# A change to a kernel

A Trainium2 kernel in raw Bass. Each change is traced through the code before it is run; then its result is given, and at the end why.

## The inputs

The reference program's inputs, by name, type and shape:

~~~text
x: float32 [2, 1024, 2048]
ctx_4096: float32 [2, 2048, 2048]
L0_xattn_x1_scale: float32 [1]
L0_xattn_x1_zp: float32 [1]
L0_xattn_x2_scale: float32 [1]
L0_xattn_x2_zp: float32 [1]
L0_ffn_weight_q3: int8 [131072, 12]
L0_ffn_weight_norm: float32 [131072, 1]
L0_ffn_bias: float32 [2048]
~~~

## The kernel

This version passes the check below. Parts that the changes do not touch are left out, as marked.

~~~python
import concourse.bass as bass
from concourse import mybir
from contextlib import ExitStack
P = 128
B, M, D = 2, 1024, 2048
N = 512
NC = D // N
T = D // P
RT = M // P
NT = B * RT
I = 4
G = NT // I
H1 = B * NC * RT // I
GROUP = 32
BYTES = D * 3 // 8
BP = BYTES // P
EPS = 1e-5
RSQRT_SEED = float(0x5F3759DF)
ROUND = 12582912.0
NEWTON = 3
XL = 7 + 3 * NEWTON
COLS = 32
# ... lines 23 to 29 stand in the diff
                                mybir.dt.int16, mybir.dt.uint8)
    ALU = mybir.AluOpType
    ACT = mybir.ActivationFunctionType
    AX = mybir.AxisListType
    x_rows = x.rearrange("b m n -> (b m) n")
    out_rows = out.rearrange("b m n -> (b m) n")
    x1_rows = nc.dram_tensor("x1_scratch", [NT * P, D], fp32, kind="Internal").ap()
    stack = ExitStack()
    with stack:
# ... lines 39 to 44 left out
        def u1T_rows(b, r, half):
            rows_ = W[:, NC - 1 - b].rearrange("p a t n -> p (a t n)")
            if half is None:
                return rows_[:, bass.ds(r * D, D)]
            return rows_[:, bass.ds(r * D + half * (D // 2), D // 2)]
# ... lines 50 to 54 left out
        full = sb("full", [P, D], fp32)
        quant = full[:, :].bitcast(i16)
        ctx_q = quant[:, 0:D]
        x_q = quant[:, D:2 * D]
        rows = sb("rows", [P, 2, D], fp16)
        full_h = full[:, :].bitcast(fp16).rearrange("p (a n) -> p a n", a=2)
        def y_parts(g, i):
            return full_h[:, :] if isinstance(g, int) and g == 0 and i % 2 == 1 else rows[:, :]
        def y_part(g, i, part):
            return y_parts(g, i)[:, part].rearrange("p (t q) -> p t q", t=T)
        def by_slice(row):
            return row.rearrange("p (q t) -> p t q", t=T)
        resid = sb("resid", [P, I, N], fp32)
        misc = sb("misc", [P, D], fp32)
# ... lines 69 to 73 left out
        norms_all = scratch[:, 0:2 * N]
        wtmp = scratch[:, 2 * N:5 * N]
        y_in = [full[:, :], scratch[:, 0:D]]
        wf = wtmp[:, 0:2 * N].rearrange("p (a n) -> p a n", a=2)
        codes = wf.bitcast(i32)
# ... lines 79 to 88 left out
        def raw(c):
            area = scratch[:, 0:2 * N] if c < 2 else spare[:, stage_at[c]:stage_at[c] + 2 * N]
            return (area.bitcast(u8)[:, 0:NC * BYTES].rearrange("p (o k) -> p o k", o=NC),
                    area[:, 3 * D // 8:D // 2].rearrange("p (o k) -> p o k", o=NC))
# ... lines 93 to 107 left out
        inv1, inv2, c1, c2, d1, d2, s12, d1c, s12d2, kd1, amax, gmax, wexp, wscale = (
# ... lines 109 to 126 left out
        normsall_loaded = sem("normsall_loaded")
        ctx_loaded = [sem(f"ctx_loaded{j}") for j in range(4)]
# ... lines 129 to 131 left out
        stored = [sem(f"stored{i}") for i in range(I)]
# ... lines 133 to 143 left out
        amax_ready = sem("amax_ready")
        wscale_link = sem("wscale_link")
        ctx_rounded = sem("ctx_rounded")
        u2_ready = sem("u2_ready")
# ... lines 148 to 158 left out
        x_rounded = sem("x_rounded")
# ... lines 160 to 165 left out
        acc_ready = sem("acc_ready")
        resid_ready = sem("resid_ready")
        tile_done = sem("tile_done")
# ... lines 169 to 180 left out
        word_link = sem("word_link")
        code_link = sem("code_link")
        wf_ready = sem("wf_ready")
        wh_ready = sem("wh_ready")
        wl_ready = sem("wl_ready")
        block = stack.enter_context(nc.Block())
        def tiles_before(h, i):
            return I * h + i + 1
# ... lines 189 to 195 stand in the diff
            def load_y0(i):
                if i == 0:
                    sp.wait_ge(acc_ready, RT * NC)
                    for n in range(I):
                        sp.wait_ge(stored[n], 16 * (RT - 1))
                sp.dma_start(y0_in[:, i], x1_rows[i * P:(i + 1) * P, :]).then_inc(y0_loaded[i], 16)
            def load_x1(g, i):
                y = g * I + i
                if isinstance(g, int) and g == 1 and i < 2:
# ... lines 205 to 208 left out
            def load_weights(c):
                if c == 0:
                    sp.wait_ge(amax_ready, 1)
                elif c == 1:
                    sp.wait_ge(code_link, 16)
                elif c == 2:
# ... lines 215 to 221 left out
            wn_chunks = wn.rearrange("g b -> (g b)").rearrange("(o p k) -> p o k", p=P, k=D // GROUP)
            for n, v in ((0, s1), (1, z1)):
                sp.dma_start(par[:, n:n + 1], v.partition_broadcast(P)).then_inc(par_loaded, 16)
            def first_x(m):
                if m >= 4:
                    sp.wait_ge(x_rounded, m - 3)
                left = 0
                if m < 2:
                    left = D // 2
                    sp.dma_start(x_in[:, m, 0:left], x_rows[m * P:(m + 1) * P, 0:left]).then_inc(x_left[m], 16)
                sp.dma_start(x_in[:, m % 4, left:D], x_rows[m * P:(m + 1) * P, left:D]).then_inc(x_loaded[m % 4], 16)
            def first_ctx(v, slot):
                if v >= 4:
                    sp.wait_ge(ctx_rounded, v - 3)
                src = ctx[0, v % 4 * 4 * P:(v % 4 + 1) * 4 * P, v // 4 * N:(v // 4 + 1) * N]
                sp.dma_start(ctx_in[:, slot].rearrange("p (t n) -> p t n", t=4),
                             src.rearrange("(t p) n -> p t n", p=P)).then_inc(ctx_loaded[slot], 16)
            for pair in range(2):
                for m in (2 * pair, 2 * pair + 1):
# ... lines 241 to 255 stand in the diff
                    if i % 2 == 1 and 2 * NC - 1 <= h <= 2 * NC + 1 and 0 <= 2 * (h - 2 * NC) + i // 2 + 1 < I:
                        load_y0(2 * (h - 2 * NC) + i // 2 + 1)
                    if i == I - 1 and h == H1 - 3:
                        load_weights(1)
                    if i == 0 and h == H1 - 1:
                        sp.wait_ge(bytesT_done, 2)
                        sp.dma_start(bias_0, bias[0:N].partition_broadcast(P)).then_inc(bias0_loaded, 16)
            sp.wait_ge(acc_ready, I * H1)
# ... lines 264 to 267 left out
            def load_resid2(n):
# ... lines 269 to 272 left out
                sp.wait_ge(stored[k % I], 16 * (k // I))
                sp.dma_start(resid[:, k % I], x1_rows[y * P:(y + 1) * P, c * N:(c + 1) * N]).then_inc(
                    resid_loaded[k % I], 16)
            def store_out(n):
                y, c = OUT_TILES[n]
                k = I * H1 + n
                sp.wait_ge(tile_done, k + 1)
                sp.dma_start(out_rows[y * P:(y + 1) * P, c * N:(c + 1) * N], resid[:, k % I]).then_inc(
                    stored[k % I], 16)
            for n in range(I - 1):
                load_resid2(n)
            for n, (y, c) in enumerate(OUT_TILES):
# ... lines 285 to 301 left out
            for i in range(I):
                sp.wait_ge(stored[i], 16 * (H1 + G * NC))
        @block.gpsimd
        def _(pool):
# ... lines 306 to 312 left out
            pool.wait_ge(amax_ready, 1)
            pool.partition_all_reduce(gmax, amax, P, bass.bass_isa.ReduceOp.max).then_inc(gmax_ready, 1)
            def save_x1(y, src):
                pool.dma_start(x1_rows[y * P:(y + 1) * P, :], src).then_inc(x1_saved[y % I], 16)
            def load_half(q):
# ... lines 318 to 320 left out
                pool.dma_start(x_half[:, a], x_rows[i * P:(i + 1) * P, a * D // 2:(a + 1) * D // 2]).then_inc(half_loaded[a], 16)
# ... lines 322 to 324 left out
            for i in range(I):
                pool.wait_ge(y0_loaded[i], 16)
                for c in range(NC):
                    a, k = c // 2, c % 2
                    pool.wait_ge(half_loaded[a], 16 * (i + 1))
                    part = y0_in[:, i, c * N:(c + 1) * N]
                    pool.tensor_tensor(part, part, x_half[:, a, k * N:(k + 1) * N], ALU.add).then_inc(x_added, 1)
# ... lines 332 to 343 left out
            for y in range(I, NT):
# ... lines 345 to 347 left out
                    q = (y - I) * NC + c
                    pool.wait_ge(piece_loaded[q % 2], 16 * (q // 2 + 1))
                    pool.tensor_tensor(y_row[:, c * N:(c + 1) * N], y_row[:, c * N:(c + 1) * N], x_piece[q % 2],
                                       ALU.add).then_inc(x_added, 1)
                    if q + 2 < (NT - I) * NC:
                        load_piece(q + 2)
                pool.wait_ge(x_added, (y + 1) * NC)
# ... lines 355 to 363 stand in the diff
                              src.rearrange("(t p) n -> p t n", p=P)).then_inc(ctx_loaded[slot], 16)
            def load_x(pair, a):
                slot = 2 * (pair % 2) + a
# ... lines 367 to 379 stand in the diff
                m, slot = pair * 2 + a, 2 * (pair % 2) + a
                act.wait_ge(x_loaded[slot], 16 * (pair // 2 + 1))
                act.wait_ge(xstat_link, pair * XL + XL)
                if not (isinstance(m, int) and m == 0):
                    act.wait_ge(u1_ready, m)
                act.activation(x_q, x_in[:, slot], ACT.Relu, bias=small[:, 6, slot:slot + 1],
                               scale=small[:, 5, slot:slot + 1]).then_inc(x_rounded, 1)
                if load is not None:
                    act.wait_ge(x_rounded, m + 1)
                    load_x(load, a)
            def transposed_x(pair, slot, b):
                m = pair * 2 + slot
                for a in range(2):
                    act.wait_ge(u1T_done, m * 2 + (a + 1))
                    act.activation(u1T_rows(b, m - RT * b, a), tp[a][:, :], ACT.Copy).then_inc(u1T_ready, 1)
            def transposed_left(m):
                act.wait_ge(u1T_done, m * 2 + 1)
                act.activation(u1T_rows(0, m, 0), tp[0][:, :], ACT.Copy).then_inc(u1T_ready, 2)
            def shift_rows(s):
                act.wait_ge(colsum_done, s + 1)
                act.activation(shift, psC[:, :], ACT.Copy, scale=d1c)
                act.activation(shift_f, psC[:, :], ACT.Copy, scale=d1c).then_inc(shift_high, 1)
# ... lines 402 to 408 stand in the diff
                act.wait_ge(bytesT_done, c + 1)
                act.wait_ge(wscale_link, 5)
                if c == 2:
                    act.wait_ge(yl_ready, I)
                elif c > 0:
                    act.wait_ge(wl_ready, UNITS * (c - c // 2))
                act.activation(scaled_of(c), psC[:, :], ACT.Copy, scale=wscale).then_inc(scaled_ready, 1)
                for w, (bank, half) in enumerate(((tpB, 0), (tpW, 1))):
# ... lines 417 to 421 left out
            def y_high(g, i):
                y = g * I + i
                if isinstance(g, int) and g == 0:
# ... lines 425 to 429 left out
                if isinstance(g, int) and g == 0:
# ... lines 431 to 433 left out
                if not (isinstance(g, int) and g == 0):
                    act.wait_ge(yT_ready, y * 16)
                elif y >= 2:
                    act.wait_ge(yT_ready, y * 16 - 16)
                elif y == 0:
                    act.wait_ge(u1T_done, 2 * NT)
                else:
                    act.wait_ge(u2_ready, 4 * B * NC)
                act.activation(y_part(g, i, 0), by_slice(src), ACT.Identity, bias=small[:, 6, i:i + 1],
                               scale=small[:, 5, i:i + 1]).then_inc(yh_ready, 1)
            def transpose_y(g, i):
                y = g * I + i
                act.wait_ge(yl_ready, y + 1)
                if not (isinstance(y, int) and y == 0):
                    act.wait_ge(yT_ready, y * 16)
# ... lines 449 to 458 stand in the diff
            act.activation(warm, par[:, 0:1], ACT.Relu)
            act.wait_ge(inv_ready, 2)
            round_ctx(0, 0)
            round_x(0, 0, None)
            round_ctx(0, 1)
            round_x(0, 1, None)
            transposed_x(0, 0, 0)
            round_ctx(1, 0)
            transposed_left(1)
            round_x(1, 0, None)
            round_ctx(1, 1)
            transposed_left(2)
            act.wait_ge(drv_ready, 1)
            shift_rows(0)
# ... lines 473 to 493 stand in the diff
                    def ctx_step(a):
                        round_ctx(h + 2, a)
                        if isinstance(j, int) and h + 3 >= 2 * B * NC:
                            return
                        act.wait_ge(ctx_rounded, h * 2 + (a + 5))
                        if isinstance(j, int):
                            load_ctx(2 * (h + 3) + a)
                        else:
                            (b0, c0), (b1, c1) = (((s + n) // NC, (s + n) % NC) for n in (1, 2))
                            row, nrow = b0 * D + (2 + a) * 4 * P, b1 * D + a * 4 * P
                            load_ctx_at(2 + a, j * (nrow - row) + row, j * ((c1 - c0) * N) + c0 * N)
# ... lines 505 to 524 stand in the diff
            shift_rows(B * NC - 1)
            y_high(0, 1)
            spread_shift(B * NC - 1)
            act.wait_ge(ctx_rounded, 4 * B * NC)
            transpose_y(0, 0)
            y_high(0, 2)
# ... lines 531 to 534 left out
            def later_tiles():
                for y in range(I, NT):
                    y_high(y // I, y % I)
                    if y < 2 * I:
                        act.wait_ge(acc_ready, I * (H1 + NC - 1) + y - I + 1)
                    else:
                        act.wait_ge(acc_ready, I * (H1 + NC) + (y - 2 * I) * NC + NC)
# ... lines 542 to 547 left out
            act.wait_ge(acc_ready, I * H1)
# ... lines 549 to 554 left out
        def _(dve):
# ... lines 556 to 567 left out
            def x_partial(pair, a, chunks=range(NC)):
                slot = 2 * (pair % 2) + a
                if pair == 0 and chunks[-1] < NC // 2:
                    dve.wait_ge(x_left[slot], 16)
                else:
                    dve.wait_ge(x_loaded[slot], 16 * (pair // 2 + 1))
                for c in chunks:
                    last = nc.vector.bn_stats(bn_x[:, a, c, :], x_in[:, slot, c * N:(c + 1) * N])
                if a == 1 and chunks[-1] == NC - 1:
                    last.then_inc(xstat_link, 1)
            def x_scale(pair):
                base = pair * XL
                cols = slice(2 * (pair % 2), 2 * (pair % 2) + 2)
                if pair >= 2:
                    dve.wait_ge(x_rounded, pair * 2 - 2)
                dve.wait_ge(xstat_link, base + 1)
                nc.vector.memset(small[:, 4, :], EPS)
                for a in range(2):
                    last = nc.vector.bn_aggr(mv_x[:, a, :], bn_x[:, a].rearrange("p c k -> p (c k)"))
                last.then_inc(xstat_link, 1)
                dve.wait_ge(xstat_link, base + 2)
                TT(small[:, 0, cols], mv_x[:, :, 1], small[:, 4, cols], ALU.add).then_inc(xstat_link, 1)
                dve.wait_ge(xstat_link, base + 3)
                rsqrt(cols, xstat_link, base + 3)
                TS(small[:, 5, cols], small[:, 1, cols], inv1, None, ALU.mult).then_inc(xstat_link, 1)
                dve.wait_ge(xstat_link, base + (5 + 3 * NEWTON))
                TT(small[:, 3, cols], mv_x[:, :, 0], small[:, 5, cols], ALU.mult).then_inc(xstat_link, 1)
                dve.wait_ge(xstat_link, base + (6 + 3 * NEWTON))
                TS(small[:, 6, cols], small[:, 3, cols], -1.0, par[:, 1:2], ALU.mult, ALU.add).then_inc(xstat_link, 1)
# ... lines 597 to 599 left out
            def take_x(pair, slot):
                m = pair * 2 + slot
                dve.wait_ge(x_rounded, m + 1)
                if not (isinstance(m, int) and m < 2):
                    dve.wait_ge(u1T_done, m * 2 - 2)
                TS(rows[:, slot], x_q, 255.0, c1, ALU.min, ALU.subtract).then_inc(u1_ready, 1)
# ... lines 606 to 612 stand in the diff
                dve.wait_ge(shift_high, s + 1)
                if s == 0:
                    dve.wait_ge(low_rows_ready, 1)
                STT(shift, shift, low_rows, shift_f, ALU.mult, ALU.subtract).then_inc(shift_ready, 1)
            def row_sums(b):
                dve.wait_ge(rowsum_done, RT * (b + 1))
# ... lines 619 to 628 stand in the diff
                for c in range(NC):
                    last = nc.vector.bn_stats(bn_1[:, i, c, :], src[:, c * N:(c + 1) * N])
                if last_one:
                    last.then_inc(ystat_link, 1)
            def y_scale(tiles, base):
                cols = slice(tiles[0], tiles[-1] + 1)
# ... lines 635 to 651 left out
            def take_y(g, i):
# ... lines 653 to 655 left out
                src = y0_in[:, i] if isinstance(g, int) and g == 0 else y_in[i % 2]
# ... lines 657 to 668 left out
            def weights_in(c):
# ... lines 670 to 673 left out
                nc.vector.tensor_copy(
                    norms_2[:, :, :].rearrange("p o (k two) -> p (o k) two", two=2),
                    norms_in.rearrange("p o k -> p (o k)").unsqueeze(2).to_broadcast(
                        [P, NC * D // GROUP, 2])).then_inc(norms2_ready, 1)
# ... lines 678 to 681 left out
            def weights_words(c):
                words = words_of(c)
                for w, (mid, low) in enumerate(((tpA[:, N:2 * N], tpA[:, 0:N]), (tpW[:, 0:N], tpB[:, N:2 * N]))):
                    dve.wait_ge(top_ready, c * 2 + 2)
                    wordf = words[:, w].bitcast(fp32)
                    STT(wordf, mid, 256.0, wordf, ALU.mult, ALU.add).then_inc(word_link, 1)
                    dve.wait_ge(word_link, c * 4 + (2 * w + 1))
                    STT(words[:, w], low, 1.0, wordf, ALU.mult, ALU.add).then_inc(word_link, 1)
            def weights_unit(n, c, word):
                words, scaled = words_of(0), scaled_of(0)
                dve.wait_ge(word_link, c * 4 + 4)
                if not (isinstance(n, int) and n == 0):
                    dve.wait_ge(wl_ready, n)
                    dve.wait_ge(code_link, n * 2)
                TS(codes[:, 0], words[:, word], 7, None, ALU.bitwise_and)
                TS(codes[:, 1], words[:, word], 3, 7, ALU.logical_shift_right, ALU.bitwise_and).then_inc(code_link, 1)
                dve.wait_ge(code_link, n * 2 + 1)
                TS(words[:, word], words[:, word], 6, None, ALU.logical_shift_right).then_inc(code_link, 1)
                dve.wait_ge(scaled_ready, c + 1)
                STT(wf, codes, -3.5, scaled.unsqueeze(1).to_broadcast([P, 2, N]), ALU.add, ALU.mult).then_inc(wf_ready, 1)
            def weights_low(n, c, t, src):
                dve.wait_ge(wh_ready, n + 1)
                TT(W[:, c, 1, bass.ds(t, 2), :], src, W[:, c, 0, bass.ds(t, 2), :], ALU.subtract).then_inc(wl_ready, 1)
# ... lines 705 to 725 left out
            x_partial(0, 0, range(0, 1))
# ... lines 727 to 729 left out
            x_partial(0, 0, range(1, 2))
# ... lines 731 to 733 left out
            x_partial(0, 0, range(2, 3))
# ... lines 735 to 737 left out
            x_partial(0, 0, range(3, 4))
            dve.wait_ge(drv_link, 4)
            TS(kd1, d1, float(D), None, ALU.mult)
            TT(s12d2, s12, d2, ALU.mult)
            TS(d1c, d1, -1.0 / COPIES, None, ALU.mult).then_inc(drv_ready, 1)
            x_partial(0, 1, range(0, 2))
            x_partial(0, 1, range(2, 4))
            dve.wait_ge(inv_ready, 2)
            x_scale(0)
            dve.wait_ge(drv_ready, 1)
            dve.wait_ge(const_set, 3)
            nc.vector.tensor_reduce(out=low_rows, in_=ident_f[:, :].rearrange("p (g k) -> p g k", k=COLS)[:, :, COPIES:COLS],
                                    axis=AX.XY, op=ALU.add).then_inc(low_rows_ready, 1)
            take_ctx(0, 0, 0, 0)
            take_x(0, 0)
            x_partial(1, 0, range(0, 2))
            take_ctx(0, 1, 0, 1)
            x_partial(1, 0, range(2, 4))
            take_x(0, 1)
            x_partial(1, 1)
            x_scale(1)
# ... lines 759 to 831 stand in the diff
                        finish_x1(h, 0, s)
                        if s <= NC:
                            y_tiles = ()
                        elif s == NC + 1:
                            y_tiles = (j,)
                        else:
                            y_tiles = (2, 3) if j == 0 else ()
                        for i in y_tiles:
                            dve.wait_ge(x_added, (i + 1) * NC)
                            y_partial(y0_in[:, i], i, i == I - 1)
# ... lines 842 to 850 stand in the diff
                        if j == 0:
                            take_y(0, 0)
                            finish_x1(h, 0, s)
                            finish_x1(h, 1, s)
                            take_y(0, 1)
                            finish_x1(h, 2, s)
                            weights_in(1)
                            finish_x1(h, 3, s)
                        else:
                            finish_x1(h, 0, s)
                            finish_x1(h, 1, s)
# ... lines 862 to 878 stand in the diff
            dve.wait_ge(bias0_loaded, 16)
            def residual(h, i, n, bias_part):
                dve.wait_ge(resid_loaded[i], (h - H1) * 16 + 16)
                STT(resid[:, i], resid[:, i], rowadd[:, bass.ds(n, 1)], bias_part,
                    ALU.add, ALU.add).then_inc(resid_ready, 1)
            def finish_out(h, i):
                dve.wait_ge(resid_ready, (h - H1) * I + (i + 1))
                dve.wait_ge(acc_ready, h * I + (i + 1))
                STT(resid[:, i], acc[i][:, :], wexp, resid[:, i], ALU.mult, ALU.add).then_inc(tile_done, 1)
# ... lines 888 to 897 left out
            def chunk_step(c):
# ... lines 899 to 905 left out
                for u in range(UNITS):
                    weights_unit2(w, u)
                    if u > 0:
                        weights_low(w * UNITS + u - 1, w, 2 * (u - 1), unit_buffers(w)[1][:, (u - 1) % 2])
# ... lines 910 to 917 left out
                weights_low(w * UNITS + UNITS - 1, w, 2 * (UNITS - 1), unit_buffers(w)[1][:, 1])
# ... lines 919 to 935 left out
        def _(pe):
            def transpose_x(pair, slot):
                m = pair * 2 + slot
                pe.wait_ge(u1_ready, m + 1)
                for a in range(2):
                    if a == 1 and 2 <= m <= 4:
                        pe.wait_ge(u1T_low, m - 1)
                    elif m > 0:
                        pe.wait_ge(u1T_ready, m * 2 + (a - 1))
                    for t in range(T // 2):
                        k = a * T // 2 + t
                        last = nc.tensor.transpose(tp[a][:, t * P:(t + 1) * P],
                                                   rows[:, slot, k * P:(k + 1) * P], ident_h[:, :])
                    last.then_inc(u1T_done, 1)
# ... lines 950 to 962 left out
            def sum_slices(s, q0, q1):
                if s > 0:
                    pe.wait_ge(spread_ready, s)
                for t in range(4 * q0, 4 * q1):
                    g = t % (P // COLS)
                    last = nc.tensor.matmul(psC[g * COLS:(g + 1) * COLS, :], ones_h[:, 0:COLS], u2[:, s % 2, t, :],
                                            start=(t < P // COLS), stop=(t >= T - P // COLS))
                if q1 == 4:
                    last.then_inc(colsum_done, 1)
            def slices1(i, s, r, ts):
                for t in ts:
                    last = nc.tensor.matmul(acc[i][:, :], u1T_rows(s // NC, r, None)[:, t * P:(t + 1) * P],
                                            u2[:, s % 2, t, :], start=(t == 0), stop=(t == T - 1))
                if ts[-1] == T - 1:
                    last.then_inc(acc_ready, 1)
            def sum_rows(s, r):
                b = s // NC
                for t in range(T):
                    last = nc.tensor.matmul(sums[:, bass.ds(RT * b + r, 1)], u1T_rows(b, r, None)[:, t * P:(t + 1) * P],
                                            ones_h[:, 0:1], start=(t == 0), stop=(t == T - 1))
                last.then_inc(rowsum_done, 1)
            def spread_columns(s):
                pe.wait_ge(shift_ready, s + 1)
                nc.tensor.matmul(psC[:, :], ones_h[:, :], shift, start=True, stop=True).then_inc(spread_done, 1)
            def product1(h, i, s, j):
                b = s // NC
                if s % NC == 0:
                    pe.wait_ge(u1T_ready, (j * I + (RT * b + i + 1)) * 2)
                    if s == 0 and j == 0:
                        pe.wait_ge(u1T_low, i)
                if not (isinstance(h, int) and h == 0):
                    pe.wait_ge(tile_done, h * I + (i + 1 - I))
# ... lines 995 to 1001 stand in the diff
                for t in range(T):
                    yh, yl = yT[:, i, 0, t, :], yT[:, i, 1, t, :]
                    wh, wl = W[:, c, 0, t, :], W[:, c, 1, t, :]
                    nc.tensor.matmul(acc[bank][:, :], yh, wh, start=(t == 0), stop=False)
                    nc.tensor.matmul(acc[bank][:, :], yh, wl, start=False, stop=False)
                    last = nc.tensor.matmul(acc[bank][:, :], yl, wh, start=False, stop=(t == T - 1))
                last.then_inc(acc_ready, 1)
# ... lines 1009 to 1011 left out
            for q in range(4):
                if q == 3:
                    transpose_x(1, 0)
                pe.wait_ge(u2_ready, q + 1)
                sum_slices(0, q, q + 1)
                for i in range(2):
                    if q == 0:
                        pe.wait_ge(u1T_ready, 2 * i + 2)
                        if i == 1:
                            pe.wait_ge(u1T_low, 1)
                    slices1(i, 0, i, range(4 * q, 4 * q + 4))
            sum_rows(0, 0)
            product1(0, 2, 0, 0)
            transpose_x(1, 1)
# ... lines 1026 to 1044 stand in the diff
                        if s == WPREP - 1 and j == 1 and i == I - 1:
                            pe.wait_ge(spread_ready, WPREP)
                            pe.wait_ge(u1T_ready, 2 * NT)
                            pe.wait_ge(rowsum_ready, 1)
                            transpose_weights(0)
                        product1(h, i, s, j)
                        if s == B * NC - 1 and (j, i) == (1, 0):
                            pe.wait_ge(spread_ready, B * NC)
# ... lines 1053 to 1060 stand in the diff
                pe.wait_ge(wl_ready, c * UNITS + UNITS)
                for i in range(I):
                    pe.wait_ge(yT_ready, i * 16 + 16)
                    product2((c + H1) * I + i, i, i, c)
                    if i == 2 and c + 2 < NC:
                        pe.wait_ge(word_link, 4 * (c + 2))
                        transpose_weights(c + 2)
# ... lines 1068 to 1073 left out
            with pe.Fori(1, G) as g:
# ... lines 1075 to 1078 left out
def kernel(**inputs):
# ... lines 1080 to 1091 left out
    args.append(nc.dram_tensor("out_0", (B, M, D), _mybir.dt.float32, kind="ExternalOutput").ap())
# ... lines 1093 to 1095 left out
~~~

## The check

Each version is built for the chip and then run in the instruction-level simulator with its race detector on. The run must end, and the outputs must be finite and agree with the reference within bounds. A version can fail by a data race, a semaphore race, a deadlock, NaN or inf, wrong values, a read of memory that it has not written, or a refusal by the build. The simulator fills memory that was never written with NaN and refuses most reads of bytes that still belong to an earlier tile.

## Change 1, to the kernel above

~~~diff
--- before.py
+++ after.py
@@ -23,7 +23,9 @@
 COPIES = COLS // 2
 YL = 7 + 3 * NEWTON
 UNITS = T // 2
-WPREP = 3
+WPREP = 4
+UNITS_AT = {8: (0, 1), 9: (2, 3), 10: (4,), 11: (5,), 12: (6,), 13: (7,)}
+HALVES = [(0, 0), (1, 0), (0, 1), (1, 1)] + [(s, j) for s in range(2, B * NC) for j in range(2)]
 OUT_TILES = [(y, c) for c in range(NC) for y in range(I)] + [(y, c) for y in range(I, NT) for c in range(NC)]
 def build(nc, x, ctx, s1, z1, s2, z2, wq, wn, bias, out):
     fp32, fp16, i32, i16, u8 = (mybir.dt.float32, mybir.dt.float16, mybir.dt.int32,
@@ -189,7 +191,7 @@
         @block.sync
         def _(sp):
             def store_x1(h, i):
-                s, j = h // 2, h % 2
+                s, j = HALVES[h]
                 n, c = RT * (s // NC) + I * j + i, s % NC
                 sp.wait_ge(tile_done, tiles_before(h, i))
                 sp.dma_start(x1_rows[n * P:(n + 1) * P, c * N:(c + 1) * N], resid[:, i]).then_inc(stored[i], 16)
@@ -241,15 +243,13 @@
                     first_x(m)
                 for v in (2 * pair, 2 * pair + 1):
                     first_ctx(v, (v + 2) % 4)
-            first_x(4)
-            first_x(5)
-            first_x(6)
-            first_x(7)
-            first_ctx(4, 2)
-            first_ctx(5, 3)
+            for v in range(4, 8):
+                first_ctx(v, (v + 2) % 4)
+            for m in range(4, 8):
+                first_x(m)
             sp.dma_start(norms_all.rearrange("p (o k) -> p o k", k=D // GROUP), wn_chunks).then_inc(normsall_loaded, 16)
             for h in range(H1):
-                if h == 4:
+                if h == 6:
                     load_weights(0)
                 for i in range(I):
                     store_x1(h, i)
@@ -355,9 +355,11 @@
                 save_x1(y, y_row)
         @block.scalar
         def _(act):
+            def ctx_slot(v):
+                return (v + 2) % 4 if v < 12 else 2 + v % 2
             def load_ctx(v):
                 b, c, q = v // 16, v // 4 % NC, v % 4
-                load_ctx_at(2 + v % 2, b * D + q * 4 * P, c * N)
+                load_ctx_at(ctx_slot(v), b * D + q * 4 * P, c * N)
             def load_ctx_at(slot, row, col):
                 src = ctx_rows[bass.ds(row, 4 * P), bass.ds(col, N)]
                 act.dma_start(ctx_in[:, slot].rearrange("p (t n) -> p t n", t=4),
@@ -367,13 +369,9 @@
                 act.dma_start(x_in[:, slot], x_rows[(pair * 2 + a) * P:(pair * 2 + a + 1) * P, :]).then_inc(x_loaded[slot], 16)
             def round_ctx(vp, a):
                 v = vp * 2 + a
-                if isinstance(vp, int) and vp < 2:
-                    slot = (v + 2) % 4
-                    act.wait_ge(ctx_loaded[slot], 16)
-                else:
-                    slot = 2 + a
-                    act.wait_ge(ctx_loaded[slot], vp * 16)
-                if not (isinstance(v, int) and v == 0):
+                slot = ctx_slot(v)
+                act.wait_ge(ctx_loaded[slot], 16 * (v // 4 + 1) if v < 12 else 16 * (vp - 2))
+                if v > 0:
                     act.wait_ge(u2_ready, v)
                 act.activation(ctx_q, ctx_in[:, slot], ACT.Relu, bias=par[:, 3:4], scale=inv2).then_inc(ctx_rounded, 1)
             def round_x(pair, a, load):
@@ -402,7 +400,7 @@
             def spread_shift(s):
                 act.wait_ge(spread_done, s + 1)
                 if s >= 2:
-                    act.wait_ge(tile_done, RT * (s - 1))
+                    act.wait_ge(tile_done, RT * (s - 1) if s > 2 else RT + I)
                 act.activation(column_term(s), psC[:, :], ACT.Copy, scale=s12).then_inc(spread_ready, 1)
             def weights_prep(c):
                 act.wait_ge(normsT_done, c + 1)
@@ -449,10 +447,11 @@
                 act.dma_start(yT[:, i].rearrange("p a t m -> p (a t) m"),
                               y_parts(g, i).rearrange("p a n -> p (a n)"), transpose=True).then_inc(yT_ready, 16)
             ctx_rows = ctx.rearrange("b k n -> (b k) n")
-            def ctx_unit(v):
+            def ctx_unit(v, load=None):
                 round_ctx(v // 2, v % 2)
-                act.wait_ge(ctx_rounded, v + 1)
-                load_ctx(v + 2)
+                if load is not None:
+                    act.wait_ge(ctx_rounded, v + 1)
+                    load_ctx(load)
             for n, v in ((2, s2), (3, z2)):
                 act.dma_start(par[:, n:n + 1], v.partition_broadcast(P)).then_inc(par_loaded, 16)
             act.wait_ge(par_loaded, 64)
@@ -473,21 +472,33 @@
             round_x(1, 1, None)
             transposed_left(3)
             spread_shift(0)
-            round_x(2, 0, 4)
-            round_x(2, 1, 4)
+            ctx_unit(4, 8)
+            ctx_unit(5, 9)
+            ctx_unit(6, 10)
+            round_x(2, 0, None)
+            ctx_unit(7, 11)
+            round_x(2, 1, None)
             transposed_x(2, 0, 0)
-            ctx_unit(4)
-            round_x(3, 0, 5)
+            shift_rows(1)
+            act.wait_ge(x_rounded, 6)
+            load_x(4, 0)
+            load_x(4, 1)
             transposed_x(2, 1, 0)
-            round_x(3, 1, 5)
-            ctx_unit(5)
+            spread_shift(1)
+            round_x(3, 0, None)
+            round_x(3, 1, None)
             transposed_x(3, 0, 0)
-            ctx_unit(6)
             transposed_x(3, 1, 0)
-            ctx_unit(7)
+            act.wait_ge(x_rounded, 8)
+            load_x(5, 0)
+            load_x(5, 1)
+            ctx_unit(8, 12)
+            ctx_unit(9, 13)
+            ctx_unit(10)
             round_x(4, 0, 6)
+            ctx_unit(11)
             round_x(4, 1, 6)
-            for s in range(1, B * NC - 1):
+            for s in range(2, B * NC - 1):
                 shift_rows(s)
                 def step(j):
                     h = j + 2 * s
@@ -505,20 +516,20 @@
                     ctx_step(0)
                     if j == 0:
                         spread_shift(s)
-                    if s in (1, 2):
-                        transposed_x(h + 2, 0, 1)
-                        if h < 5:
-                            round_x(h + 3, 0, h + 5 if h < 3 else None)
-                        transposed_x(h + 2, 1, 1)
+                    if h in (4, 5, 6, 7):
+                        transposed_x(h, 0, 1)
+                    if h in (4, 5, 6):
+                        round_x(h + 1, 0, h + 3 if h < 5 else None)
+                    if h in (4, 5, 6, 7):
+                        transposed_x(h, 1, 1)
                     ctx_step(1)
                     if s == B * NC - 2 and j == 1:
                         y_high(0, 0)
-                    if s in (1, 2) and h < 5:
-                        round_x(h + 3, 1, h + 5 if h < 3 else None)
-                    if s == 2 and j == 1:
+                    if h in (4, 5, 6):
+                        round_x(h + 1, 1, h + 3 if h < 5 else None)
+                    if h == 7:
                         weights_prep(0)
-                    if s >= WPREP:
-                        n = j + 2 * (s - WPREP)
+                    for n in UNITS_AT.get(h, ()):
                         weights_high(n, 0, n * 2, wf)
                 for j in range(2):
                     step(j)
@@ -606,7 +617,7 @@
             def take_ctx(vp, slot, s, q):
                 dve.wait_ge(ctx_rounded, vp * 2 + (slot + 1))
                 if s >= 2:
-                    dve.wait_ge(acc_ready, RT * (s - 1))
+                    dve.wait_ge(acc_ready, RT * (s - 1) if s > 2 else RT + I)
                 TS(u2[:, s % 2, bass.ds(q * 4, 4), :], ctx_q.rearrange("p (t n) -> p t n", t=4),
                    255.0, c2, ALU.min, ALU.subtract).then_inc(u2_ready, 1)
             def shift_low(s):
@@ -619,10 +630,8 @@
                 nc.vector.tensor_copy(rowsum[:, RT * b:RT * (b + 1)], sums[:, RT * b:RT * (b + 1)]).then_inc(rowsum_ready, 1)
             def finish_x1(h, i, s):
                 dve.wait_ge(spread_ready, s + 1)
-                if s > 0:
+                if h > 0:
                     dve.wait_ge(stored[i], h * 16)
-                elif h > 0:
-                    dve.wait_ge(stored[i], 16)
                 dve.wait_ge(acc_ready, h * I + (i + 1))
                 STT(resid[:, i], acc[i][:, :], s12, column_term(s), ALU.mult, ALU.add).then_inc(tile_done, 1)
             def y_partial(src, i, last_one):
@@ -759,73 +768,88 @@
             take_ctx(1, 0, 0, 2)
             transposed_right(1)
             take_x(1, 0)
-            x_partial(2, 0)
             take_ctx(1, 1, 0, 3)
             transposed_right(2)
             shift_low(0)
             take_x(1, 1)
             transposed_right(3)
+            take_ctx(2, 0, 1, 0)
+            finish_x1(0, 0, 0)
+            x_partial(2, 0)
+            finish_x1(0, 1, 0)
+            take_ctx(2, 1, 1, 1)
             x_partial(2, 1)
+            finish_x1(0, 2, 0)
             x_scale(2)
-            for s in range(B * NC):
+            take_ctx(3, 0, 1, 2)
+            finish_x1(0, 3, 0)
+            take_x(2, 0)
+            take_ctx(3, 1, 1, 3)
+            x_partial(3, 0)
+            take_x(2, 1)
+            shift_low(1)
+            x_partial(3, 1)
+            finish_x1(1, 0, 1)
+            finish_x1(1, 1, 1)
+            finish_x1(1, 2, 1)
+            finish_x1(1, 3, 1)
+            x_scale(3)
+            take_x(3, 0)
+            take_x(3, 1)
+            finish_x1(2, 0, 0)
+            x_partial(4, 0)
+            finish_x1(2, 1, 0)
+            x_partial(4, 1)
+            finish_x1(2, 2, 0)
+            x_scale(4)
+            finish_x1(2, 3, 0)
+            take_ctx(4, 0, 2, 0)
+            take_ctx(4, 1, 2, 1)
+            x_partial(5, 0)
+            finish_x1(3, 0, 1)
+            take_ctx(5, 0, 2, 2)
+            take_x(4, 0)
+            x_partial(5, 1)
+            finish_x1(3, 1, 1)
+            take_ctx(5, 1, 2, 3)
+            take_x(4, 1)
+            finish_x1(3, 2, 1)
+            finish_x1(3, 3, 1)
+            row_sums(0)
+            dve.wait_ge(normsall_loaded, 16)
+            nc.vector.tensor_reduce(out=amax, in_=norms_all, axis=AX.X, op=ALU.max,
+                                    apply_absolute_value=True).then_inc(amax_ready, 1)
+            for s in range(2, B * NC):
                 b, c = s // NC, s % NC
-                if s > 0:
-                    shift_low(s)
+                shift_low(s)
                 if s == WPREP:
                     weights_words(0)
                 if s == NC + 1:
                     row_sums(1)
                 def step(j):
                     h = j + 2 * s
-                    n = j + 2 * (s - WPREP)
-                    if s == 0 and j == 0:
-                        x_partial(3, 0)
-                        finish_x1(h, 0, s)
-                        take_x(2, 0)
-                        x_partial(3, 1)
-                        finish_x1(h, 1, s)
-                        take_x(2, 1)
-                        x_scale(3)
-                        take_ctx(2, 0, 1, 0)
-                        finish_x1(h, 2, s)
-                        take_x(3, 0)
-                        finish_x1(h, 3, s)
-                        take_x(3, 1)
-                        x_partial(4, 0)
-                        take_ctx(2, 1, 1, 1)
-                        x_partial(4, 1)
-                    elif s == 0:
-                        finish_x1(h, 0, s)
-                        take_ctx(3, 0, 1, 2)
-                        finish_x1(h, 1, s)
-                        x_scale(4)
-                        take_ctx(3, 1, 1, 3)
-                        finish_x1(h, 2, s)
-                        take_x(4, 0)
-                        x_partial(5, 0)
-                        take_x(4, 1)
-                        x_partial(5, 1)
-                        finish_x1(h, 3, s)
-                    elif s in (1, 2):
-                        if h < 5:
-                            x_scale(h + 3)
-                        else:
+                    if s in (2, 3):
+                        pair = h + 1 if 3 <= h <= 6 else None
+                        part = h + 2 if 2 <= h <= 5 else None
+                        if pair:
+                            x_scale(pair)
+                        if h == 7:
                             weights_scale()
                         take_ctx(h + 2, 0, s + 1, j * 2)
-                        if h < 4:
-                            x_partial(h + 4, 0)
+                        if part:
+                            x_partial(part, 0)
                         finish_x1(h, 0, s)
-                        if h == 5:
+                        if h == 7:
                             weights_in(0)
                         finish_x1(h, 1, s)
-                        if h < 5:
-                            take_x(h + 3, 0)
+                        if pair:
+                            take_x(pair, 0)
                         take_ctx(h + 2, 1, s + 1, j * 2 + 1)
-                        if h < 4:
-                            x_partial(h + 4, 1)
+                        if part:
+                            x_partial(part, 1)
                         finish_x1(h, 2, s)
-                        if h < 5:
-                            take_x(h + 3, 1)
+                        if pair:
+                            take_x(pair, 1)
                         finish_x1(h, 3, s)
                     elif s < B * NC - 1:
                         take_ctx(h + 2, 0, s + 1, j * 2)
@@ -842,9 +866,13 @@
                         finish_x1(h, 1, s)
                         take_ctx(h + 2, 1, s + 1, j * 2 + 1)
                         finish_x1(h, 2, s)
-                        weights_unit(n, 0, (s - WPREP) // 2)
+                        units = UNITS_AT[h]
+                        if len(units) > 1:
+                            weights_unit(units[0], 0, units[0] // 4)
+                            weights_low(units[0], 0, units[0] * 2, wf)
+                        weights_unit(units[-1], 0, units[-1] // 4)
                         finish_x1(h, 3, s)
-                        weights_low(n, 0, n * 2, wf)
+                        weights_low(units[-1], 0, units[-1] * 2, wf)
                         if s == B * NC - 2 and j == 0:
                             y_scale(range(I), 0)
                     else:
@@ -862,17 +890,8 @@
                             take_y(0, 2)
                             finish_x1(h, 2, s)
                             finish_x1(h, 3, s)
-                if s < WPREP or s > NC:
-                    for j in range(2):
-                        step(j)
-                else:
-                    with dve.Fori(0, 2) as j:
-                        step(j)
-                if s == 1:
-                    row_sums(0)
-                    dve.wait_ge(normsall_loaded, 16)
-                    nc.vector.tensor_reduce(out=amax, in_=norms_all, axis=AX.X, op=ALU.max,
-                                            apply_absolute_value=True).then_inc(amax_ready, 1)
+                for j in range(2):
+                    step(j)
             dve.wait_ge(rowsum_ready, B)
             TS(rowadd[:, :], rowsum[:, :], kd1, s12d2, ALU.add, ALU.mult).then_inc(rowadd_link, 1)
             dve.wait_ge(rowadd_link, 1)
@@ -995,7 +1014,10 @@
                 slices1(i, s, j * I + i, range(T))
                 if (j, i) == (0, 1 if s < WPREP else 0):
                     spread_columns(s)
-                if s % NC == 0:
+                if (s, j, i) == (NC, 0, 1):
+                    pe.wait_ge(word_link, 4)
+                    sum_rows(s, 0)
+                if s % NC == 0 and (s, j, i) != (NC, 0, 0):
                     sum_rows(s, j * I + i)
             def product2(k, bank, i, c):
                 pe.wait_ge(tile_done, k + (1 - I))
@@ -1026,19 +1048,26 @@
             spread_columns(0)
             sum_rows(0, 1)
             product1(0, 3, 0, 0)
-            for i in range(2):
-                transpose_x(2, i)
-            for i in range(I):
-                product1(1, i, 0, 1)
-                if i < 2:
-                    transpose_x(3, i)
-            for s in range(1, B * NC):
+            for q in range(4):
+                pe.wait_ge(u2_ready, 4 + q + 1)
+                sum_slices(1, q, q + 1)
+                for i in range(I):
+                    if q == 0:
+                        pe.wait_ge(tile_done, i + 1)
+                    slices1(i, 1, i, range(4 * q, 4 * q + 4))
+                    if (q, i) in ((2, I - 1), (3, 2)):
+                        transpose_x(2, q - 2)
+            spread_columns(1)
+            for h, (s, j) in enumerate(HALVES[2:4], start=2):
+                for i in range(I):
+                    if h == 2 and i < 2:
+                        transpose_x(3, i)
+                    product1(h, i, s, j)
+            for s in range(2, B * NC):
                 pe.wait_ge(u2_ready, 4 * (s + 1))
                 if s == WPREP:
                     pe.wait_ge(scaled_ready, 1)
                 sum_slices(s, 0, 4)
-                if s == NC:
-                    pe.wait_ge(word_link, 4)
                 def step(j):
                     h = j + 2 * s
                     for i in range(I):
@@ -1053,8 +1082,8 @@
                             pe.wait_ge(rowsum_ready, B)
                             pe.wait_ge(word_link, 4)
                             transpose_weights(1)
-                        if s in (1, 2) and i % 2 == 0:
-                            transpose_x(h + 2, i // 2)
+                        if h in (4, 5, 6, 7) and i < 2:
+                            transpose_x(h, i)
                 for j in range(2):
                     step(j)
             def chunk_products(c):
~~~

### Trace

1. Hunks in order.
 - Constants: WPREP 3 to 4, UNITS_AT, and HALVES, which maps h=0..3 to (0,0),(1,0),(0,1),(1,1) and then h=2s+j.
 - SP: store_x1 uses HALVES; ctx 4..7 load before x 4..7; load_weights(0) moves to h=6.
 - ACT: ctx_slot, the ctx_loaded counts, the tile_done wait in spread_shift, ctx_unit, a new prologue, and h-keyed x work.
 - DVE: the acc_ready wait in take_ctx, the stored wait in finish_x1, an unrolled prologue for s=0,1, units by UNITS_AT, no Fori.
 - PE: sum_rows(4,0) is delayed, slice 1 is interleaved by quarters, then come halves 2 and 3, with x transposes at h=4..7.

2. Are the u2 and column-term double buffers safe under the new order? Slice 0 is used at h=0 and h=2, slice 1 at h=1 and h=3. `RT + I` is 12, so acc_ready 12 means h=0..2 are finished and u2[:,0] is free. For s=3 the wait is 16, which covers h=0..3. spread_shift(2) waits for tile_done 12 and s=3 for 16, the same count on the DVE side. sum_slices(1) waits for spread_ready 1 before it writes psC. Both hold.

3. ctx_loaded. Slot 2 receives v=0,4,8,12,14: 16,32,48,64,80. round_ctx asks 16*(v//4+1) = 16,32,48, then 16*(6-2)=64 and 16*(7-2)=80. Slot 0 receives v=2,6,10: 16,32,48. Each load follows the rounding of the slot's previous content: first_ctx(4) waits for ctx_rounded 1, and ctx_unit(4, 8) waits for 5. ctx_unit(8,12) and (9,13) load the pair that h=4 rounds; h=4 loads 14,15; h=12 loads 30,31; h=13 returns. No slot has two loads in flight.

4. x_in. SP loads m=4..7 behind x_rounded 1..4. ACT loads pair 4 (slots 0,1) after x_rounded 6 and pair 5 after 8. Pair 6 follows the roundings of m=8,9, and pair 7 is loaded at h=4. round_x(4) waits for 48, the third load. x_scale follows each pair's bn_stats, and bn_x is rewritten only after the bn_aggr wait. xstat_link goes up by 16 per pair, with no partial moved in front of an earlier scale.

5. Can the SP reorder hang? first_ctx(7) needs ctx_rounded 4, which ACT reaches before round_x(1,1) without m=4. No.

6. Deadlock, slice 1 on PE. q=0 needs u2_ready 5 and tile_done 1..4.
 - DVE gives take 4, F(0,0), F(0,1), take 5, F(0,2), x_scale(2), take 6, F(0,3); these need ACT roundings 4,5,6, which follow spread_shift(0) directly.
 - q=3 needs u2_ready 8: take_x(4) needs x_rounded 5, after ctx 6; then ctx 7.
 - transpose_x(2,0), after q=2, needs u1_ready 5 and u1T_ready at least 7, given by transposed_left(3) as 8.
 - transpose_x(2,1), inside q=3, needs u1_ready 6 and u1T_ready 9,10. ACT supplies these in transposed_x(2,0), before shift_rows(1).
 - colsum_done 2 comes at the head of q=3, so shift_rows(1), shift_low(1), spread_columns(1) and spread_shift(1) run in turn.

7. Halves 2 and 3. transpose_x(3,0) needs u1_ready 7. take_x(6) follows F(1,0..3), which need spread_ready 2, acc_ready 5..8 and stored 16; all available. product1(2,0,0,1) waits for u1T_ready 10 and tile_done 5. transpose_x(3,1) needs u1T_ready 13,14 from transposed_x(3,0), which sits after round_x(3,1) on ACT and needs u1T_done 13,14 from transpose_x(3,0). product1(2,2) needs 14. Takes 8..11 alternate with ctx_unit 8..11; tx8 and tx9 need x_rounded 9 and 10, in ACT's order. rowsum_done 8 follows h=2, so amax_ready is reachable.

8. h=4. spread_columns(2) comes after product1(4,1) and before transpose_x(4,1). The latter needs u1T_ready 17, from transposed_x(4,0), which follows spread_shift(2). Its spread_done 3 is already given. No cycle. h=6 follows the same order with s=3.

9. Weight preparation. At h=7, i=3, PE waits for spread_ready 4, u1T_ready 32 and rowsum_ready 1. Pair 7 was transposed at i=0,1, and ACT copies it before ctx_step(1). DVE's weights_in(0) follows F(7,0), and SP loads the bytes after half 5. weights_prep(0) ends ACT's h=7. sum_slices(4) waits for scaled_ready 1, so psC is not overwritten early.

10. The word_link wait used to stand before all of s=4. In between now run product1(8,0), into acc[0], spread_columns(4), into psC, and the slices of product1(8,1), into acc[1]; sum_rows(4,0) waits for word_link 4 at i=1 before touching sums, and no transpose_x follows h=7. DVE's weights_words(0) needs top_ready 2 and shift_high 5, neither behind product1(8,1). All eight rows are still summed: r=0 and 1 at i=1, then 2..7.

11. Units. h=8 does units 0,1, h=9 does 2,3, h=10..13 do 4..7. Word n//4 is right. ACT's weights_high order is 0..7; unit 1 waits for wl_ready 1 and code_link 2, so wf is not overwritten early. code_link reaches 16 before SP's load_weights(1).

12. Stores. h*16 on stored[i] holds for every h, one store per bank per half. load_y0(0) needs stored 112, so halves 0..6 are in DRAM; rows 0..3 of batch 0 come from halves 0,1,4,6. Correct.

13. Does anything alias ctx_in slots 0,1, now live until v=11? The layout lines are left out. The printed order helps: v=11 is taken by DVE before amax_ready, and the Pool's x1 work and load_weights(0) wait for amax_ready. ACT rounds v=11 before it copies batch 1's u1T. An earlier user cannot be shown.

14. PSUM: interleaved groups use different banks, and psC groups use separate quadrants. The Trainium skill's PSUM page says `first_mm` clears only the bank and quadrants written, so the open acc groups survive.

15. Weighing: no printed fault. The riskiest access is take_ctx(4,0,2,0) overwriting u2[:,0] while half 3 runs; `RT + I` closes it. The residual risk is the unseen layout of slots 0 and 1. The forecast is a pass.

Verdict before the run: it passes the check (chance of passing: 82 in 100).

### Result

The version passed the check. It also gave the right result on a Trainium2 chip.

## Why change 1 passed

A near version failed with a data race:

~~~text
RaceCondition: Single-core race (core 0)
WRITE(resid) without proper synchronization with prior op READ(resid) that updates stored0 to 32, but this WRITE only waited on stored0 >= 16. The prior op is SDMA packets on HWDGE queue of SP (qSPDynamicHW) engines 0,1,2,3,4,5,6,7,8,9,10,11,12,13,14,15 (#25 on engine 0).
Prior Instruction I-90 :  SP DMACopy wait:S[tile_done]>=5 out=[dt.float32@x1_scratch_set+512:[[2048, 128], [1, 512]]] in=[dt.float32@resid_set:[[2048, 128], [1, 512]]] queue=qSPDynamicHW mode=Copy oob_is_err=True cce_op=AluOpType.bypass single_packet=False ant_dge_precooked=True  update:S[stored0]+=16
[cut]
~~~

From that version to this one:

~~~diff
--- before.py
+++ after.py
@@ -631,8 +631,6 @@
             def finish_x1(h, i, s):
                 dve.wait_ge(spread_ready, s + 1)
-                if s > 0:
+                if h > 0:
                     dve.wait_ge(stored[i], h * 16)
-                elif h > 0:
-                    dve.wait_ge(stored[i], 16)
                 dve.wait_ge(acc_ready, h * I + (i + 1))
                 STT(resid[:, i], acc[i][:, :], s12, column_term(s), ALU.mult, ALU.add).then_inc(tile_done, 1)
@@ -788,7 +786,7 @@
             take_x(2, 0)
             take_ctx(3, 1, 1, 3)
-            shift_low(1)
             x_partial(3, 0)
             take_x(2, 1)
+            shift_low(1)
             x_partial(3, 1)
             finish_x1(1, 0, 1)
@@ -1058,6 +1056,6 @@
                         pe.wait_ge(tile_done, i + 1)
                     slices1(i, 1, i, range(4 * q, 4 * q + 4))
-                    if (q, i) in ((2, I - 1), (3, 0)):
-                        transpose_x(2, (q, i) == (3, 0))
+                    if (q, i) in ((2, I - 1), (3, 2)):
+                        transpose_x(2, q - 2)
             spread_columns(1)
             for h, (s, j) in enumerate(HALVES[2:4], start=2):
~~~

The easiest break is the reuse of `resid[:, i]` once `HALVES` separates h from s. Half 2 is `(0, 1)`, so `finish_x1(2, i, 0)` runs with s=0 after halves 0 and 1 have both stored from the same slot. Those two stores bring `stored[i]` to 32. The passing code waits for `h * 16`, which is 32 at h=2.

The near version kept `if s > 0` and, for s=0 with h>0, waited for 16. In the old order s=0 meant only h=0 and 1, so 16 was exact. At h=2 it covers the first store only. The message shows this: the prior reader waits for `tile_done` 5, which is `tiles_before(1, 0)`, writes at offset 512, which is c=1, and takes `stored0` to 32. It is therefore the store of half 1. The unnamed writer is likely `finish_x1(2, 0, 0)`.

The deciding rule comes from the message and the code: a write over a DMA's source must be ordered after that DMA, and a wait on its semaphore for that must reach that DMA's full completion count. The Trainium skill's DMA page agrees that only the full increment shows that a transfer is done.

The other reordered buffers also hold. `RT + I` = 12 covers halves 0 to 2 before slice 2 overwrites `u2[:, 0]` or its column term.

The trace in hindsight. The forecast was right. Step 12 decided it, with "h*16 on stored[i] holds for every h, one store per bank per half", though it never set the s-keyed wait of 16 beside the 32 needed at h=2. The step ranked as riskiest was the `u2` reuse, which is sound. Step 10 is slightly wrong in saying that the `word_link` wait stood before all of s=4: `sum_slices(4, 0, 4)` already ran in front of it, and the products, `spread_columns(4)` and the `sum_rows` calls came after it. This does not change the conclusion. Step 6 left out the `u1T_low` wait of 3 in `transpose_x(2, 0)`. Step 13 rested on the left-out layout of `ctx_in`. The simulator pass settles that doubt for the checker, and the correct chip result shows no harm in that run.

To carry over. When a change reorders halves so that the slice index no longer rises with the half index, recount every completion wait keyed to the slice, and compare it with the number of stores already issued from the reused slot.
